# Re-wrapping long lines in the fused attention and adapter-FFN kernel: semaphore declarations, the order-table reader on the sync queue, and the weight-reload callbacks on the Pool queue

A Trainium2 kernel in raw Bass, reviewed for correctness before it was run.

## The reference

~~~python
import numpy as np
import jax
import jax.numpy as jnp
def _softmax(x, axis=-1):
    return jax.nn.softmax(x, axis=axis)
def _gelu(x):
    return jax.nn.gelu(x, approximate=True)
def _silu(x):
    return jax.nn.silu(x)
def _sigmoid(x):
    return jax.nn.sigmoid(x)
def _layernorm(x, axis=-1, eps=1e-05):
    m = jnp.mean(x, axis=axis, keepdims=True)
    v = jnp.var(x, axis=axis, keepdims=True)
    return (x - m) / jnp.sqrt(v + eps)
def _scatter_add(tgt, idx, src, axis=0):
    return tgt.at[idx].add(src)
def _segment_sum(src, seg, n):
    return jax.ops.segment_sum(src, seg, n)
kernel_name = 'mk_adaln_attn_ffn_d1_seqx_r4_ed4c62'
def setup_inputs(seed: int=0):
    np.random.seed(seed)
    _w = jnp.asarray
    def _rec_inputs():
        import jax
        import jax.numpy as jnp
        _rk = jax.random.key(seed)
        x = -7.109e-05 + 0.9999 * jax.random.normal(jax.random.fold_in(_rk, 1), (128, 64, 1024), jnp.float32)
        _lenS = 64 - jax.random.randint(jax.random.fold_in(_rk, 7), (128,), 0, max(1, 64 // 4) + 1, jnp.int32)
        _lenS2 = 64 - jax.random.randint(jax.random.fold_in(_rk, 8), (128,), 0, max(1, 64 // 4) + 1, jnp.int32)
        itok_B_0_15 = jax.random.randint(jax.random.fold_in(_rk, 11), (128,), 0, 16, jnp.int32)
        return (x, itok_B_0_15)
    x, itok_B_0_15 = _rec_inputs()
    def _L0_cond_setup():
        import jax, jax.numpy as jnp
        import numpy as np
        NUM_CONDITIONS = 16
        IN_CH = 64
        OUT_CH = 64
        B = 64
        T = 1024
        key = jax.random.key(seed)
        k_x, k_w, k_c = jax.random.split(key, 3)
        x = jax.random.normal(k_x, (B, IN_CH, T), dtype=jnp.float32)
        bound = float(np.sqrt(6.0 / IN_CH))
        weights = jax.random.uniform(k_w, (NUM_CONDITIONS, IN_CH, OUT_CH), dtype=jnp.float32, minval=-bound, maxval=bound)
        condition = jax.random.randint(k_c, (B,), 0, NUM_CONDITIONS, dtype=jnp.int64)
        return {'x': x, 'weights': weights, 'condition': condition}
    _L0_cond_all = _L0_cond_setup()
    _L0_cond_in = {k: v for k, v in _L0_cond_all.items() if k in ('weights',)}
    del _L0_cond_all
    def _L0_attn_setup():
        import jax, jax.numpy as jnp
        import numpy as np
        H = 1024
        D = H // 4
        key = jax.random.key(seed)
        k1, k2, k3, k4, k5 = jax.random.split(key, 5)
        x = jax.random.normal(k1, (4, 1024, H), dtype=jnp.float32)
        s_in = 1.0 / np.sqrt(H)
        Wqkv = jax.random.normal(k2, (H, 3 * D), dtype=jnp.float32) * s_in
        bqkv = jax.random.normal(k3, (3 * D,), dtype=jnp.float32) * 0.01
        Wo = jax.random.normal(k4, (D, H), dtype=jnp.float32) * (1.0 / np.sqrt(D))
        bo = jax.random.normal(k5, (H,), dtype=jnp.float32) * 0.01
        return {'x': x, 'Wqkv': Wqkv, 'bqkv': bqkv, 'Wo': Wo, 'bo': bo}
    _L0_attn_all = _L0_attn_setup()
    _L0_attn_in = {k: v for k, v in _L0_attn_all.items() if k in ('Wqkv', 'bqkv', 'Wo', 'bo')}
    del _L0_attn_all
    def _L0_cond2_setup():
        import jax, jax.numpy as jnp
        import numpy as np
        MAX_LORAS = 16
        IN, OUT = (1024, 1024)
        B, S = (8, 512)
        key = jax.random.key(seed)
        k1, k2, k3 = jax.random.split(key, 3)
        x = jax.random.normal(k1, (B, S, IN), dtype=jnp.float32)
        adapter_ids = jax.random.randint(k2, (B,), 0, MAX_LORAS)
        weight = jax.random.normal(k3, (MAX_LORAS, OUT, IN), dtype=jnp.float32) * 0.02
        return {'x': x, 'adapter_ids': adapter_ids, 'weight': weight}
    _L0_cond2_all = _L0_cond2_setup()
    _L0_cond2_in = {k: v for k, v in _L0_cond2_all.items() if k in ('weight',)}
    del _L0_cond2_all
    def _L0_ffn_setup():
        import jax, jax.numpy as jnp
        import numpy as np
        RANKS = (8, 16, 32, 64)
        TOPK = 1
        SCALING = 1.0 / 4
        key = jax.random.key(seed)
        ks = jax.random.split(key, 7)
        D_IN, D_OUT, MAX_R, N_RANKS = (1024, 1024, 64, len(RANKS))
        B_, S_ = (4, 512)
        return {'hidden_states': jax.random.normal(ks[0], (B_, S_, D_IN), jnp.float32), 'W': jax.random.normal(ks[1], (D_OUT, D_IN), jnp.float32) * 0.02, 'b': jax.random.normal(ks[2], (D_OUT,), jnp.float32) * 0.02, 'A': jax.random.normal(ks[3], (MAX_R, D_IN), jnp.float32) * 0.02, 'B': jnp.zeros((D_OUT, MAX_R), jnp.float32) + jax.random.normal(ks[4], (D_OUT, MAX_R), jnp.float32) * 0.02, 'gate_w': jax.random.normal(ks[5], (N_RANKS, D_IN), jnp.float32) * 0.02, 'gate_b': jax.random.normal(ks[6], (N_RANKS,), jnp.float32) * 0.02}
    _L0_ffn_all = _L0_ffn_setup()
    _L0_ffn_in = {k: v for k, v in _L0_ffn_all.items() if k in ('W', 'b', 'A', 'B', 'gate_w', 'gate_b')}
    del _L0_ffn_all
    return {'x': x, 'itok_B_0_15': itok_B_0_15, 'L0_cond_weights': _L0_cond_in['weights'], 'L0_attn_Wqkv': _L0_attn_in['Wqkv'], 'L0_attn_bqkv': _L0_attn_in['bqkv'], 'L0_attn_Wo': _L0_attn_in['Wo'], 'L0_attn_bo': _L0_attn_in['bo'], 'L0_cond2_weight': _L0_cond2_in['weight'], 'L0_ffn_W': _L0_ffn_in['W'], 'L0_ffn_b': _L0_ffn_in['b'], 'L0_ffn_A': _L0_ffn_in['A'], 'L0_ffn_B': _L0_ffn_in['B'], 'L0_ffn_gate_w': _L0_ffn_in['gate_w'], 'L0_ffn_gate_b': _L0_ffn_in['gate_b']}
def reference(x, itok_B_0_15, L0_cond_weights, L0_attn_Wqkv, L0_attn_bqkv, L0_attn_Wo, L0_attn_bo, L0_cond2_weight, L0_ffn_W, L0_ffn_b, L0_ffn_A, L0_ffn_B, L0_ffn_gate_w, L0_ffn_gate_b):
    import jax
    import jax.numpy as jnp
    def _L0_cond_ref(x, weights, condition):
        import jax, jax.numpy as jnp
        import numpy as np
        NUM_CONDITIONS = 16
        IN_CH = 64
        OUT_CH = 64
        B = 64
        T = 1024
        W = weights[condition]
        return jnp.einsum('bct,bcd->bdt', x, W)
    def _L0_attn_ref(x, Wqkv, bqkv, Wo, bo):
        import jax, jax.numpy as jnp
        import numpy as np
        H = 1024
        D = H // 4
        B, S, C = x.shape
        d = C // 4
        qkv = jnp.einsum('bsc,cf->bsf', x, Wqkv) + bqkv
        qkv = qkv.reshape(B, S, 3, d)
        q, k, v = (qkv[:, :, 0], qkv[:, :, 1], qkv[:, :, 2])
        scale = 1.0 / jnp.sqrt(jnp.float32(d)).astype(x.dtype)
        attn = jnp.einsum('bqd,bkd->bqk', q, k) * scale
        attn = jax.nn.softmax(attn, axis=-1)
        out = jnp.einsum('bqk,bkd->bqd', attn, v)
        return jnp.einsum('bqd,dc->bqc', out, Wo) + bo
    def _L0_cond2_ref(x, adapter_ids, weight):
        import jax, jax.numpy as jnp
        import numpy as np
        MAX_LORAS = 16
        IN, OUT = (1024, 1024)
        B, S = (8, 512)
        w = weight[adapter_ids]
        return jnp.einsum('bsi,boi->bso', x, w)
    def _L0_ffn_ref(hidden_states, W, b, A, B, gate_w, gate_b):
        import jax, jax.numpy as jnp
        import numpy as np
        RANKS = (8, 16, 32, 64)
        TOPK = 1
        SCALING = 1.0 / 4
        bsz, seq, d_in = hidden_states.shape
        out = jnp.einsum('bsd,od->bso', hidden_states, W) + b
        x = hidden_states.reshape(-1, d_in)
        scores = x @ gate_w.T + gate_b
        probs = jax.nn.softmax(scores, axis=-1)
        routing_weights, selected = jax.lax.top_k(probs, TOPK)
        routing_weights = routing_weights / jnp.sum(routing_weights, axis=-1, keepdims=True)
        lora_outputs = jnp.stack([x @ A[:r, :].T @ B[:, :r].T for r in RANKS], axis=1)
        sel = jnp.take_along_axis(lora_outputs, selected[:, :, None], axis=1)
        final = jnp.sum(sel * routing_weights[:, :, None], axis=1)
        return out + final.reshape(bsz, seq, -1)
    x = x + _L0_attn_ref(_L0_cond_ref(x, L0_cond_weights, itok_B_0_15), L0_attn_Wqkv, L0_attn_bqkv, L0_attn_Wo, L0_attn_bo)
    x = x + _L0_ffn_ref(_L0_cond2_ref(x, itok_B_0_15, L0_cond2_weight), L0_ffn_W, L0_ffn_b, L0_ffn_A, L0_ffn_B, L0_ffn_gate_w, L0_ffn_gate_b)
    return x
_drawn_inputs = setup_inputs
def setup_inputs(seed=0):
    import zlib
    import numpy as np
    out = dict(_drawn_inputs(seed))
    spreads = {}
    factors = {'L0_attn_bqkv': 5.138, 'L0_attn_bo': 6.374, 'L0_ffn_b': 3.541, 'L0_ffn_gate_b': 29.758}
    for name, (base, spread) in spreads.items():
        noise = np.random.default_rng([zlib.crc32(name.encode()), seed]).standard_normal(out[name].shape)
        drawn = base * np.exp(spread * noise) if base else spread * noise
        out[name] = jnp.asarray(drawn.astype(out[name].dtype))
    for name, factor in factors.items():
        out[name] = (out[name] * factor).astype(out[name].dtype)
    return out
~~~

## The kernel before

This version passed the check below.

Parts that the change does not touch are left out, as marked.

~~~python
from contextlib import ExitStack
import concourse.bass as bass
from concourse import mybir
F32, F16, I32 = mybir.dt.float32, mybir.dt.float16, mybir.dt.int32
ALU = mybir.AluOpType
ACT = mybir.ActivationFunctionType
AX = mybir.AxisListType
P = 128
S = 64
T = 1024
K = T // P
DH = 256
NC = 16
R = 64
RANKS = (8, 16, 32, 64)
G4 = len(RANKS)
RG = R + G4
BT = K * S
PT2 = 2 * BT
GR = 2 * PT2
RING = 4
PART = 2
STAGE = 2
PARTS = K // PART
SX = 16.0
SZ = 4.0
SC = 16.0
SW = 256.0
SP = 256.0
SU = 32.0
SO = SZ * SU
SQ = SZ * SC
EXP_SCALE = 1.0 / (SQ * SQ * DH ** 0.5)
MASKED = -1.0e30
B_QK, B_V, B_O, B_F, NBIAS = 0, 4, 6, 14, 22
def wait(eng, sem, i, a, b):
    if isinstance(i, int):
        if a * i + b > 0:
            eng.wait_ge(sem, a * i + b)
    else:
        assert a + b > 0, "the first looped step would wait for nothing: peel it"
        eng.wait_ge(sem, a * i + b)
def build(nc, NB, x_in, ids_in, wc_in, wqkv_in, wo_in, w2_in, w_in, ag_in, bl_in, bias_in, gb_in, out, x1):
    NP = NB // 2
    GA = NP // 2
    IA = GA // 2
    NSL, GB, IB = NP, GA, IA
    assert GA % RING == 0 and NB <= P
    FA = 8 * GA
    ctx = ExitStack()
    with ctx:
        def sb(name, shape, dt):
            return ctx.enter_context(nc.sbuf_tensor(name, shape, dt))
        def sem(name):
            return ctx.enter_context(nc.semaphore(name))
        xr = sb("xr", [P, RING * GR], F32)
        stage = sb("stage", [P, STAGE, PART * T], F32)
        w2 = sb("w2", [P, 2, 2 * K * T], F16)
        wf = sb("wf", [P, 2 * K * T], F16)
        wf_h = wf[:, 0:K * T].rearrange("p (k n) -> p k n", k=K)
        wf_l = wf[:, K * T:].rearrange("p (k n) -> p k n", k=K)
        NQ = 3 * DH
        wa = w2[:, 1, :]
        wq_h = wa[:, 0:K * NQ].rearrange("p (k n) -> p k n", k=K)
        wq_l = wa[:, K * NQ:2 * K * NQ].rearrange("p (k n) -> p k n", k=K)
# ... lines 66 to 92 left out
        tt = zh_flat[:, 0:8 * P].bitcast(F32).rearrange("p (r m n) -> p r m n", r=2, m=2)
        yf = zl_flat[:, 0:8 * P].bitcast(F32).rearrange("p (r m n) -> p r m n", r=2, m=2)
        y_flat = sb("y", [P, 8 * K * P], F16)
        yhl = y_flat[:, :].rearrange("p (r k n) -> p r k n", r=2, k=K)
        yh, yl = yhl[:, :, :, 0:2 * P], yhl[:, :, :, 2 * P:4 * P]
        gt = sb("gt", [P, RG], F32)
        gs = sb("gs", [P, 2, RG], F32)
# ... lines 100 to 121 left out
        def carve(rows_, n):
            taken[0] += n
            assert taken[0] <= 2 * K * P
            return scratch[0:rows_, taken[0] - n:taken[0]]
        idc_i = sb("idc_i", [P, 1], I32)
        idr_i = sb("idr_i", [P, NB], I32)
# ... lines 128 to 141 left out
        per_c = sb("per_c", [NC, 5], F32)
        rank_c = sb("rank_c", [NC, 1], F32)
        ab = sb("ab", [1, 2 * NSL], I32)
        late = sb("late", [1, 2], F32)
        order = sb("order", [1, NB + 2 * NSL + 2 * NC + 2], I32)
        SRC, WAY, NEED, LIST, THRU = 0, NB, NB + NSL, NB + 2 * NSL, NB + 2 * NSL + NC
        BEGIN = THRU + NC
        bank = [ctx.enter_context(nc.psum_tensor(f"bank{n}", [P, 512], F32)) for n in range(8)]
        zps = [[bank[0], bank[1]], [bank[2], bank[3]]]
        qkps, chps, wops = bank[4], bank[5], [bank[6], bank[7]]
        c2ps, fps, gps, trps = bank[0:4], [bank[4], bank[5]], bank[6], bank[7]
        mtps = trps[:, 0:P].bitcast(F16)
        s_ids, s_bias, s_gb = sem("ids_loaded"), sem("biases_loaded"), sem("gate_bias_loaded")
        s_x_first = sem("x_of_pair_0_loaded")
        s_pst = [sem(f"pool_stage{n}_loaded") for n in range(STAGE)]
        s_wh, s_wl = sem("weight_hi_made"), sem("weight_lo_made")
        s_pc, s_pw = sem("pool_hi_scaled"), sem("pool_chunk_made")
        s_cst, s_pm0, s_zero = sem("constants_made"), sem("pool_memsets"), sem("zeros_made")
        s_bq = sem("scaled_biases")
        s_sort, s_sp = sem("sort_step"), sem("sort_products")
        s_order = sem("order_ready")
        s_x = [sem("x_even_loaded"), sem("x_odd_loaded")]
        s_st = [sem("x1_even_stored"), sem("x1_odd_stored")]
        s_last = sem("x1_last_stored")
        s_out = [sem("out_even_stored"), sem("out_odd_stored")]
        s_wc = [sem(f"mix{n}_loaded") for n in range(4)]
        s_xh, s_xl = sem("x_hi"), sem("x_lo")
        s_z, s_zh, s_zl = sem("z_done"), sem("z_hi"), sem("z_lo")
        s_wch, s_wcl = sem("mix_hi"), sem("mix_lo")
        s_qk, s_qkh, s_qkl = sem("qk_done"), sem("qk_hi"), sem("qk_lo")
        s_s, s_sm, s_e, s_r, s_p = sem("scores_done"), sem("scores_masked"), sem("exp_done"), sem("sum_inverted"), sem("probs_ready")
        s_t, s_pth, s_ptl = sem("probs_transposed"), sem("pt_hi"), sem("pt_lo")
        s_u, s_uh, s_ul = sem("u_done"), sem("u_hi"), sem("u_lo")
        s_o, s_oh, s_ol = sem("o_done"), sem("o_hi"), sem("o_lo")
        s_fs = sem("ffn_chunk_summed")
        s_f, s_ft, s_res = sem("out_chunk_done"), sem("out_chunk_biased"), sem("out_chunk_residual")
        s_turn_sp, s_turn_dve, s_turn_pool = sem("sp_turns"), sem("dve_turns"), sem("pool_turns")
        s_c2, s_tt, s_yf, s_yh, s_yl = sem("y_set_done"), sem("y_hilo_copied"), sem("y_summed"), sem("y_hi"), sem("y_lo")
        s_g, s_gt, s_gs = sem("gate_done"), sem("gate_hilo_copied"), sem("gate_summed")
        s_chain, s_dd, s_ee, s_m = sem("gating_step"), sem("gate_shifted"), sem("gate_exp"), sem("middle_ready")
        s_mt, s_mT = sem("middle_transposed"), sem("middle_copied")
        early = w2[:, 0, :].bitcast(F32)
        chunks = []
        for k in range(K):
            chunks.append((wqkv_in[:, k * NQ:(k + 1) * NQ], early[:, k * NQ:(k + 1) * NQ], wq_h[:, k, :], wq_l[:, k, :]))
        for k in range(2):
            chunks.append((wo_in[:, k * T:(k + 1) * T], early[:, K * NQ + k * T:K * NQ + (k + 1) * T],
                           wo_h[:, k, :], wo_l[:, k, :]))
        chunks.append((ag_in.rearrange("p (k n) -> p k n", k=K), stage[:, 0, 0:K * RG].rearrange("p (k n) -> p k n", k=K),
                       ag[:, :, 0:RG], ag[:, :, RG:2 * RG]))
        chunks.append((bl_in, stage[:, 1, 0:T], bl_h[:, :], bl_l[:, :]))
        NCH = len(chunks)
        s_chunk = [sem(f"chunk{n}_loaded") for n in range(NCH)]
        def group_cols(g, lo=0, n=GR):
            return xr[:, bass.ds((g % RING) * GR + lo, n)]
        def batch_view(i, q, b):
            v = group_cols(2 * i + q // 2, (q % 2) * PT2 + b * BT, BT)
            return v.rearrange("p (k s) -> p k s", k=K)
        def split_view(q, b, half):
            return xs[:, q % 2, :, half * P + b * S:half * P + (b + 1) * S]
        def chunk_view(g, m):
            return group_cols(g).rearrange("p (b k s) -> p b k s", b=4, k=K)[:, :, m, :]
        def group_before(i, u):
            if u == 1:
                return i, 0
            return None if isinstance(i, int) and i == 0 else (i - 1, 1)
        def out_share(q, n, last):
            if last and q >= 2:
                return [] if q == 2 else [2 * n, 2 * n + 1]
            return [4 * (q % 2) + n]
        def x_ready(eng, i, q, phase_b):
            u = (q // 2) % 2
            n = q // 4
            if phase_b:
                wait(eng, s_x[u], i, 64, 16 * IA + 64 * (n + 1))
            elif isinstance(i, int) and i == 0 and q == 0:
                eng.wait_ge(s_x_first, 16)
            else:
                wait(eng, s_x[u], i, 16, 16 * (n + 1))
        block = ctx.enter_context(nc.Block())
        @block.sync
        def _(sp):
            def load_x(i, u):
                sp.dma_start(group_cols(2 * i + u), x_in[bass.ds(2 * i + u, 1), :, :].rearrange("a p n -> (a p) n")
                             ).then_inc(s_x[u], 16)
            def load_mix(i, q):
                n = q % 4
                wait(sp, s_wcl, i, 4, q - 3)
                sp.sem_inc(s_turn_sp, 1)
                for b in range(2):
                    e = sp.value_load(idr_i[0:1, bass.ds(8 * i + 2 * q + b, 1)], min_val=0, max_val=NC - 1)
                    dst = wcf[b * S:(b + 1) * S, n, :].rearrange("p (t d) -> p t d", t=2)[:, :, b * S:(b + 1) * S]
                    src = wc_in[bass.ds(e, 1), :, :, :].rearrange("a c t d -> (a c) t d")
                    sp.dma_start(dst, src).then_inc(s_wc[n], 16)
            def load_chunk(n):
                src, dst, _, _ = chunks[n]
                sp.dma_start(dst, src).then_inc(s_chunk[n], 16)
            def store_x1(i, u):
                wait(sp, s_res, i, 16, 8 * (u + 1))
                sp.sem_inc(s_turn_sp, 1)
                sp.dma_start(x1[bass.ds(4 * (2 * i + u), 4), :, :].rearrange("b p n -> p b n"),
                             group_cols(2 * i + u).rearrange("p (b n) -> p b n", b=4)).then_inc(s_st[u], 16)
            sp.dma_start(idr_i[:, :], ids_in.to_broadcast([P, NB])).then_inc(s_ids, 16)
            sp.dma_start(idc_i[0:NB, :], ids_in.rearrange("a b -> b a")).then_inc(s_ids, 16)
            sp.dma_start(group_cols(0, 0, PT2), x_in[0, :, 0:PT2]).then_inc(s_x_first, 16)
            for n in range(2):
                load_chunk(n)
            sp.dma_start(bias[:, :], bias_in).then_inc(s_bias, 16)
            for n in range(2, 5):
                load_chunk(n)
            sp.dma_start(group_cols(0, PT2, PT2), x_in[0, :, PT2:GR]).then_inc(s_x[0], 16)
            sp.wait_ge(s_ids, 32)
            sp.wait_ge(s_zero, 1)
            load_chunk(5)
            load_mix(0, 0)
            for n in range(6, K):
                load_chunk(n)
            load_mix(0, 1)
            for n in range(K, NCH):
                load_chunk(n)
            for h in range(2):
                sp.dma_start(gb[:, h, :], gb_in.to_broadcast([P, G4])).then_inc(s_gb, 16)
            load_x(0, 1)
            def body(i, first=False, last=False):
                for u in range(2):
                    if not last:
                        wait(sp, s_st[u], i, 16, 0)
                        sp.sem_inc(s_turn_sp, 1)
                        wait(sp, s_x[u], i, 16, 16)
                        sp.sem_inc(s_turn_sp, 1)
                        load_x(i + 1, u)
                    for j in range(2):
                        q = 2 * u + j
                        if not (last and q >= 2):
                            load_mix(i, q + 2)
                    if u == 1:
                        store_x1(i, 0)
                    elif not first:
                        store_x1(i - 1, 1)
            body(0, first=True)
            with sp.Fori(1, IA - 1) as i:
                body(i)
            def batches(i, u):
                return [sp.value_load(order[0:1, bass.ds(SRC + 4 * (2 * i + u) + b, 1)], min_val=0, max_val=NB - 1)
                        for b in range(4)]
            sp.wait_ge(s_order, 1)
            firsts = [batches(0, u) for u in range(2)]
            begin_even, begin_last = [sp.value_load(order[0:1, BEGIN + n:BEGIN + n + 1], min_val=1, max_val=16 * IA + 33)
                                      for n in range(2)]
            sp.wait_ge(s_st[0], 16 * (IA - 1))
            body(IA - 1, last=True)
            def load_slots(i, u, rs):
                for b, r in enumerate(rs):
                    sp.dma_start(group_cols(2 * i + u, b * BT, BT),
                                 x1[bass.ds(r, 1), :, :].rearrange("a p n -> (a p) n")).then_inc(s_x[u], 16)
            def store_out(i, u):
                rs = batches(i, u)
                wait(sp, s_res, i, 16, FA + 8 * (u + 1))
                sp.sem_inc(s_turn_sp, 1)
                for b, r in enumerate(rs):
                    sp.dma_start(out[bass.ds(r, 1), :, :].rearrange("a p n -> (a p) n"),
                                 group_cols(2 * i + u, b * BT, BT)).then_inc(s_out[u], 16)
            sp.wait_ge(s_st[1], 16 * (IA - 1))
            sp.wait_ge(s_st[0], begin_even)
            sp.sem_inc(s_turn_sp, 1)
            sp.wait_ge(s_last, begin_last)
            sp.sem_inc(s_turn_sp, 1)
            load_slots(0, 0, firsts[0])
            sp.wait_ge(s_st[0], 16 * IA)
            sp.wait_ge(s_last, 33)
            load_slots(0, 1, firsts[1])
            def body_b(i, first=False, last=False):
                for u in range(2):
                    if not last:
                        rs = batches(i + 1, u)
                        wait(sp, s_out[u], i, 64, 0)
                        sp.sem_inc(s_turn_sp, 1)
                        wait(sp, s_x[u], i, 64, 16 * IA + 64)
                        sp.sem_inc(s_turn_sp, 1)
                        load_slots(i + 1, u, rs)
# ... lines 322 to 333 left out
        def _(pool):
# ... lines 335 to 359 left out
            def load(src, st):
                pool.dma_start(stage[:, st, :], src).then_inc(s_pst[st], 16)
            def split(hi, lo, t, reload):
                for k in range(PARTS):
                    n = PARTS * t + k
# ... lines 365 to 369 left out
                        pool.tensor_scalar(hi[:, c], st, SW, 1.0, ALU.mult, ALU.mult).then_inc(s_pc, 1)
                        pool.tensor_scalar(st, st, SW, 1.0, ALU.mult, ALU.mult).then_inc(s_pc, 1)
                    for h, (st, c) in enumerate(chunk):
                        pool.wait_ge(s_pc, 2 * (PART * n + h + 1))
                        pool.tensor_tensor(lo[:, c], st, hi[:, c], ALU.subtract).then_inc(s_pw, 1)
                    pool.wait_ge(s_pw, PART * (n + 1))
                    reload(k)
            def reloader(here, after):
                def reload(k):
                    if k < PARTS - STAGE:
                        here(k + STAGE)
                    else:
                        after(k + STAGE - PARTS)
                return reload
            def load_w(k):
                load(w_in[:, k * PART * T:(k + 1) * PART * T], k % STAGE)
            def load_w2(r):
                def part(k):
                    pool.sem_inc(s_turn_pool, 1)
                    e = pool.value_load(order[0:1, bass.ds(LIST + r, 1)], min_val=0, max_val=NC - 1)
                    load(w2_in[bass.ds(e, 1), :, k * PART * T:(k + 1) * PART * T].rearrange("a p n -> (a p) n"),
                         k % STAGE)
                return part
            pool.wait_ge(s_wl, NCH)
            pool.wait_ge(s_order, 1)
            for k in range(STAGE):
                load_w(k)
            split(wf[:, 0:K * T], wf[:, K * T:], 0, reloader(load_w, load_w2(0)))
            def condition(i, b, more=True):
                r = 2 * i + b
                split(w2[:, b, 0:K * T], w2[:, b, K * T:], r + 1, reloader(load_w2(r), load_w2(r + 1) if more else lambda k: None))
            def free_buffer(i, b):
                n = pool.value_load(order[0:1, bass.ds(THRU + 2 * i + b - 2, 1)], min_val=0, max_val=NSL)
                pool.wait_ge(s_c2, 4 * n + 1)
                pool.sem_inc(s_turn_pool, 1)
            condition(0, 0)
            pool.wait_ge(s_f, FA)
            condition(0, 1)
            with pool.Fori(1, NC // 2 - 1) as i:
                for b in range(2):
                    free_buffer(i, b)
                    condition(i, b)
            i = NC // 2 - 1
            free_buffer(i, 0)
            condition(i, 0)
            free_buffer(i, 1)
            condition(i, 1, more=False)
        @block.scalar
        def _(act):
            Copy, Iden = ACT.Copy, ACT.Identity
            def x_hi(i, q, phase_b=False):
                x_ready(act, i, q, phase_b)
                for b in range(2):
                    last = nc.scalar.activation(split_view(q, b, 0), batch_view(i, q, b), Copy, scale=SX)
                last.then_inc(s_xh, 1)
            def mix_hi(i, q):
                wait(act, s_wc[q % 4], i, 32, 32 * (q // 4 + 1))
                wait(act, s_u, i, 4, q - 1)
                nc.scalar.activation(wch[:, q % 2, :], wcf[:, q % 4, :], Copy, scale=SC).then_inc(s_wch, 1)
            def chunk_hi(n):
                _, src, hi, _ = chunks[n]
# ... lines 431 to 441 left out
            def out_chunks(i, u, ms, phase_b=False):
                n0 = FA if phase_b else 0
                for m in ms:
                    wait(act, s_f, i, 16, n0 + 8 * u + m + 1)
                    wait(act, s_res, i, 16, n0 + 8 * u + m - 1)
                    if phase_b:
                        src, b0, scale = fps[m % 2][:, 2 * P:4 * P], B_F, 1.0 / (SX * SW)
                    else:
                        src, b0, scale = wops[m % 2][:, 0:2 * P], B_O, 1.0 / (SO * SW)
                    nc.scalar.activation(ft[:, m % 2, :], src, Iden, bias=bias[:, b0 + m:b0 + m + 1],
# ... lines 452 to 458 left out
            def a_step(i, q, last=False):
# ... lines 460 to 470 left out
                oo(0)
                wait(act, s_sm, i, 4, q + 1)
                nc.scalar.activation(ex[:, :], sm[:, :], ACT.Exp, bias=soft[:, 0:1], scale=-1.0,
                                     accum_out=soft[:, 1:2]).then_inc(s_e, 1)
                if not (last and q >= 2):
                    x_hi(i, q + 2)
                oo(1)
                wait(act, s_t, i, 4, q + 1)
                nc.scalar.copy(pth[:, :], chps[:, 0:P]).then_inc(s_pth, 1)
                oo(2)
                wait(act, s_u, i, 4, q + 1)
# ... lines 482 to 492 left out
                    a_step(i, q, last)
            act.wait_ge(s_bias, 16)
            nc.scalar.activation(biasq[:, 0:4], bias[:, B_QK:B_QK + 4], Copy, scale=SQ).then_inc(s_bq, 1)
            nc.scalar.activation(biasq[:, 4:6], bias[:, B_V:B_V + 2], Copy, scale=SO).then_inc(s_bq, 1)
            act.wait_ge(s_bq, 2)
            z_hi(0, 0)
            for q in range(4):
                a_step(0, q)
                if q == 1:
                    chunk_hi(K + 2)
                    chunk_hi(K + 3)
            with act.Fori(1, IA - 1) as i:
                a_body(i)
            a_body(IA - 1, last=True)
            last_g = group_cols(GA - 1).rearrange("p (b n) -> p b n", b=4)
            def store_half(h):
                act.wait_ge(s_res, FA - 4 + 4 * h)
                n = slice(h * BT // 2, (h + 1) * BT // 2)
                act.dma_start(x1[NB - 4:NB, :, n].rearrange("b p n -> p b n"), last_g[:, :, n]).then_inc(s_last, 16)
            act.sem_inc(s_last, 1)
            out_chunks(IA - 1, 1, range(6))
            store_half(0)
            out_chunks(IA - 1, 1, range(6, K))
            store_half(1)
            def y_set(i, q, t):
                wait(act, s_c2, i, 16, 4 * q + t + 2)
                wait(act, s_yf, i, 16, 4 * q + t - 1)
                src = c2ps[t][:, :].rearrange("p (m h n) -> p m h n", m=2, h=2)
                nc.scalar.activation(tt[:, t % 2, :, :], src[:, :, 1, :], Copy, scale=1.0 / SW).then_inc(s_tt, 1)
                wait(act, s_yf, i, 16, 4 * q + t + 1)
                nc.scalar.copy(yh[:, q // 2, 2 * t:2 * t + 2, (q % 2) * P:(q % 2 + 1) * P], yf[:, t % 2, :, :]).then_inc(s_yh, 1)
            def gate_copy(i, q):
                wait(act, s_g, i, 4, q + 1)
                wait(act, s_gs, i, 4, q)
                nc.scalar.copy(gt[:, :], gps[:, RG:2 * RG]).then_inc(s_gt, 1)
            def gate_exp(i, u):
                wait(act, s_dd, i, 2, u + 1)
                nc.scalar.activation(ee[:, :, :], dd[:, :, :], ACT.Exp).then_inc(s_ee, 1)
            def middle_copy(i, u):
                wait(act, s_mt, i, 2, u + 1)
                nc.scalar.copy(mT[:, :], mtps).then_inc(s_mT, 1)
            def b_step(i, q, first=False, last=False):
                u, j = q // 2, q % 2
                pi, pu = (i, 0) if u == 1 else (i - 1, 1)
                y_set(i, q, 0)
                if q > 0:
                    gate_copy(i, q - 1)
                elif not first:
                    gate_copy(i - 1, 3)
                before = not (first and u == 0)
                if j == 0 and before:
                    gate_exp(pi, pu)
                y_set(i, q, 1)
                if not (last and q == 3):
                    x_hi(i, q + 1, phase_b=True)
                y_set(i, q, 2)
                y_set(i, q, 3)
                if j == 0 and before:
                    middle_copy(pi, pu)
                if before:
                    out_chunks(pi, pu, range(4 * j, 4 * j + 4), phase_b=True)
# ... lines 554 to 566 left out
        def _(dve):
            v = nc.vector
            v.memset(wcf[:, :, :], 0.0).then_inc(s_zero, 1)
            for a in range(2):
                for b in range(2):
                    v.memset(mask[a * S:(a + 1) * S, b * S:(b + 1) * S], 0.0 if a == b else MASKED).then_inc(s_zero, 1)
            done = [0]
            def link(ins):
# ... lines 575 to 581 left out
            link(v.tensor_copy(idr[0:NB, :], idr_i[0:NB, :]))
            link(v.tensor_scalar(own[0:NB, :], iota_e[0:NB, :], cols[0:NB, 2:3], None, ALU.is_equal))
            link(v.tensor_scalar(same[0:NB, :], idr[0:NB, :], cols[0:NB, 2:3], None, ALU.is_equal))
            link(v.tensor_tensor(same[0:NB, :], same[0:NB, :], lower[0:NB, :], ALU.mult))
            link(v.tensor_scalar(idr[0:NB, :], idr[0:NB, :], cols[0:NB, 2:3], None, ALU.is_lt))
            link(v.tensor_tensor_reduce(out=idr[0:NB, :], in0=idr[0:NB, :], in1=same[0:NB, :], scale=1.0, scalar=0.0,
                                        op0=ALU.add, op1=ALU.add, accum_out=place[0:NB, :]))
            link(v.tensor_scalar(hot[0:NB, :], iota_s[0:NB, :], place[0:NB, :], None, ALU.is_equal))
            def count_conditions():
                dve.wait_ge(s_sp, 1)
                link(v.tensor_copy(per_c[:, 3:4], trps[0:NC, 0:1]))
                link(v.tensor_scalar(per_c[:, 4:5], per_c[:, 3:4], 1.0, None, ALU.min))
                link(v.tensor_scalar(used_b[:, :], ones[0:NC, :], per_c[:, 4:5], None, ALU.mult))
            def rank_conditions():
                dve.wait_ge(s_sp, 2)
# ... lines 597 to 605 left out
            def write_order():
                link(v.tensor_copy(order[0:1, SRC:SRC + NB], rows[:, 0:NB]))
                link(v.tensor_copy(order[0:1, LIST:LIST + NC], rows[:, 2 * NB:2 * NB + NC]))
                link(v.tensor_tensor(late[:, :], rows[:, 0:2], rows[:, 2:4], ALU.max))
                link(v.tensor_tensor(late[:, 0:1], late[:, 0:1], late[:, 1:2], ALU.max))
                for n, (each, least) in enumerate(((16, 16 * (IA - 1)), (32, 1))):
                    link(v.tensor_scalar(late[:, 1:2], late[:, 0:1], float(NB - 8), float(each), ALU.is_ge, ALU.mult))
                    link(v.tensor_scalar(order[0:1, BEGIN + n:BEGIN + n + 1], late[:, 1:2], float(least), None, ALU.add))
                upto = rows[:, 2 * NB + NC:2 * NB + 2 * NC]
                occurs = rows[:, 2 * NB + 2 * NC:2 * NB + 3 * NC]
                link(v.scalar_tensor_tensor(out=upto, in0=occurs, scalar=-float(NB), in1=upto, op0=ALU.mult, op1=ALU.add))
                link(v.tensor_scalar(order[0:1, THRU:THRU + NC], upto, float(NB + 1), None, ALU.add))
                link(v.tensor_scalar(order[0:1, THRU:THRU + NC], order[0:1, THRU:THRU + NC], 1, None,
                                     ALU.logical_shift_right))
                two = rows[:, NB:2 * NB].rearrange("p (s h) -> p s h", h=2)
                first, second = ab[:, 0:NSL], ab[:, NSL:2 * NSL]
                link(v.tensor_copy(first, two[:, :, 0]))
                link(v.tensor_copy(order[0:1, NEED:NEED + NSL], two[:, :, 1]))
                link(v.tensor_scalar(first, first, 1, None, ALU.bitwise_and))
                link(v.tensor_tensor(second, two[:, :, 1], two[:, :, 0], ALU.subtract))
                link(v.tensor_scalar(second, second, 1, None, ALU.logical_shift_left))
                v.tensor_tensor(order[0:1, WAY:WAY + NSL], first, second, ALU.bitwise_or).then_inc(s_order, 1)
            def x_lo(i, q, b, phase_b=False):
                x_ready(dve, i, q, phase_b)
                wait(dve, s_xh, i, 4, (NP if phase_b else 0) + q + 1)
                e = v.scalar_tensor_tensor(out=split_view(q, b, 1), in0=batch_view(i, q, b), scalar=SX,
                                           in1=split_view(q, b, 0), op0=ALU.mult, op1=ALU.subtract)
# ... lines 633 to 657 left out
            def residual(i, u, ms, phase_b=False):
                n0 = FA if phase_b else 0
                for m in ms:
                    wait(dve, s_ft, i, 16, n0 + 8 * u + m + 1)
# ... lines 662 to 676 left out
            def a_step(i, q, last=False):
# ... lines 678 to 690 left out
                oo(0)
                wait(dve, s_s, i, 4, q + 1)
                dve.sem_inc(s_turn_dve, 1)
                v.tensor_tensor_reduce(out=sm[:, :], in0=chps[:, 0:P], in1=mask[:, :], scale=-EXP_SCALE,
                                       scalar=3.0e38, op0=ALU.add, op1=ALU.min,
                                       accum_out=soft[:, 0:1]).then_inc(s_sm, 1)
                wait(dve, s_e, i, 4, q + 1)
                v.reciprocal(soft[:, 2:3], soft[:, 1:2]).then_inc(s_r, 1)
                wait(dve, s_r, i, 4, q + 1)
                v.tensor_scalar(pn[:, :], ex[:, :], soft[:, 2:3], SP, ALU.mult, ALU.mult).then_inc(s_p, 1)
                if not (last and q >= 2):
                    x_lo(i, q + 2, 0)
# ... lines 703 to 724 left out
            for q in range(4):
# ... lines 726 to 729 left out
                if q == 2:
                    write_order()
            with dve.Fori(1, IA - 1) as i:
                a_body(i)
            a_body(IA - 1, last=True)
            residual(IA - 1, 1, range(K))
            dve.wait_ge(s_gb, 32)
            def y_set(i, q, t):
                wait(dve, s_yl, i, 16, 4 * q + t - 1)
                wait(dve, s_tt, i, 16, 4 * q + t + 1)
                src = c2ps[t][:, :].rearrange("p (m h n) -> p m h n", m=2, h=2)
                v.scalar_tensor_tensor(out=yf[:, t % 2, :, :], in0=src[:, :, 0, :], scalar=1.0 / SW, in1=tt[:, t % 2, :, :],
                                       op0=ALU.mult, op1=ALU.add).then_inc(s_yf, 1)
                wait(dve, s_yh, i, 16, 4 * q + t + 1)
                c = slice((q % 2) * P, (q % 2 + 1) * P)
                v.tensor_tensor(yl[:, q // 2, 2 * t:2 * t + 2, c], yf[:, t % 2, :, :], yh[:, q // 2, 2 * t:2 * t + 2, c],
                                ALU.subtract).then_inc(s_yl, 1)
            def gate_sum(i, q):
                wait(dve, s_gt, i, 4, q + 1)
                v.tensor_tensor(gs[:, q % 2, :], gps[:, 0:RG], gt[:, :], ALU.add).then_inc(s_gs, 1)
            STEPS = 12
            def gating(i, u, part):
                n = [0 if part == 1 else 5]
                def link(ins):
                    n[0] += 1
                    ins.then_inc(s_chain, 1)
                    wait(dve, s_chain, i, 2 * STEPS, u * STEPS + n[0])
                if part == 1:
# ... lines 758 to 765 left out
                    v.tensor_tensor(dd[:, :, :], sc[:, :, :], mx[:, :, :].to_broadcast([P, 2, G4]),
                                    ALU.subtract).then_inc(s_dd, 1)
                    return
                wait(dve, s_ee, i, 2, u + 1)
                link(v.reduce_sum(den[:, :], ee[:, :, :], axis=AX.X))
# ... lines 771 to 792 left out
            def b_step(i, q, first=False, last=False):
                u, j = q // 2, q % 2
                pi, pu = (i, 0) if u == 1 else (i - 1, 1)
                before = not (first and u == 0)
                y_set(i, q, 0)
# ... lines 798 to 827 left out
        def _(pe):
            mm = nc.tensor.matmul
            def three(dst, pairs):
                n = len(pairs)
                for k, (ah, al, bh, bl) in enumerate(pairs):
                    mm(dst, ah, bh, start=(k == 0), stop=False)
                    mm(dst, ah, bl, start=False, stop=False)
                    e = mm(dst, al, bh, start=False, stop=(k == n - 1))
                return e
            def sort_counts():
                pe.wait_ge(s_cst, 9)
# ... lines 839 to 877 left out
            def a_step(i, q, last=False):
                u, j = q // 2, q % 2
                more = not (last and q == 3)
                zz = (lambda *ks: z_part(i, q + 1, ks)) if more else (lambda *ks: None)
                r = q % 2
                before = group_before(i, u)
# ... lines 884 to 897 left out
                three(chps[:, 0:P], [(qkh[:, c, :], qkl[:, c, :], qkh[:, 2 + c, :], qkl[:, 2 + c, :])
                                     for c in range(2)]).then_inc(s_s, 1)
                zz(4, 5)
                oo(1)
                wait(pe, s_p, i, 4, q + 1)
                nc.tensor.transpose(chps[:, 0:P], pn[:, :], ident[:, :]).then_inc(s_t, 1)
                zz(6)
# ... lines 905 to 928 left out
            a_step(0, 3)
            with pe.Fori(1, IA - 1) as i:
                a_body(i)
            a_body(IA - 1, last=True)
            out_products(IA - 1, 1, range(K))
            def cond_set(i, q, t, bufs):
                wait(pe, s_yf, i, 16, 4 * q + t - 3)
                x_pair = xs[:, q % 2, :, :]
                for m in range(2):
# ... lines 938 to 940 left out
                    for h, b in enumerate(bufs):
                        hi = w2[:, b, 0:K * T].rearrange("p (k n) -> p k n", k=K)
                        lo = w2[:, b, K * T:].rearrange("p (k n) -> p k n", k=K)
                        at = slice(h * n, (h + 1) * n)
                        both = y_m.rearrange("p (l n) -> p l n", l=2)[:, :, at]
# ... lines 946 to 948 left out
                        for k in range(K):
                            e = mm(y_m[:, at], lo[:, k, c], x_pair[:, k, at], start=False, stop=(k == K - 1))
                e.then_inc(s_c2, 1)
            def gate(i, q):
                u, c = q // 2, slice((q % 2) * P, (q % 2 + 1) * P)
                wait(pe, s_yl, i, 16, 4 * q + 4)
                wait(pe, s_gs, i, 4, q)
                for k in range(K):
                    mm(gps[:, 0:2 * RG], yh[:, u, k, c], ag[:, k, :], start=(k == 0), stop=False)
                for k in range(K):
                    e = mm(gps[:, 0:RG], yl[:, u, k, c], ag[:, k, 0:RG], start=False, stop=(k == K - 1))
# ... lines 960 to 965 left out
            def ffn_main(i, u, m):
# ... lines 967 to 970 left out
                for k in range(K):
                    mm(fps[m % 2][:, 0:2 * P], wf_l[:, k, c], yh[:, u, k, :], start=False, stop=False)
            def ffn_lora(i, u, m):
                wait(pe, s_mT, i, 2, u + 1)
# ... lines 975 to 982 left out
            def b_step(i, q, first=False):
                u, j = q // 2, q % 2
                pi, pu = (i, 0) if u == 1 else (i - 1, 1)
                before = not (first and u == 0)
                way = pe.value_load(order[0:1, bass.ds(WAY + 4 * i + q, 1)], min_val=0, max_val=3)
                rank = pe.value_load(order[0:1, bass.ds(NEED + 4 * i + q, 1)], min_val=0, max_val=NC - 1)
                pe.wait_ge(s_pw, K * rank + 2 * K)
                wait(pe, s_xl, i, 4, NP + q + 1)
# ... lines 991 to 1031 left out
def kernel(x, itok_B_0_15, L0_cond_weights, L0_attn_Wqkv, L0_attn_bqkv, L0_attn_Wo, L0_attn_bo, L0_cond2_weight,
# ... lines 1033 to 1038 left out
    NB = x.shape[0]
# ... lines 1040 to 1059 left out
    args = {n: nc.dram_tensor(n, v.shape, mybir.dt.from_np(v.dtype), kind="ExternalInput").ap()
            for n, v in arrays.items()}
    out = nc.dram_tensor("out", [NB, P, BT], F32, kind="ExternalOutput").ap()
    x1 = nc.dram_tensor("x1", [NB, P, BT], F32, kind="Internal").ap()
# ... lines 1064 to 1068 left out
~~~

## The change

The edit brings long source lines under a width limit and groups helper functions with their peers. Two tuples of semaphore declarations are split. The `batches` helper moves up beside the other helpers of the sync engine, and the follow-on weight loader in `condition` gets the name `after`. The instruction streams, buffers and semaphore protocol are meant to stay as they were.

~~~diff
--- before.py
+++ after.py
@@ -168,16 +168,18 @@
         s_xh, s_xl = sem("x_hi"), sem("x_lo")
         s_z, s_zh, s_zl = sem("z_done"), sem("z_hi"), sem("z_lo")
         s_wch, s_wcl = sem("mix_hi"), sem("mix_lo")
         s_qk, s_qkh, s_qkl = sem("qk_done"), sem("qk_hi"), sem("qk_lo")
-        s_s, s_sm, s_e, s_r, s_p = sem("scores_done"), sem("scores_masked"), sem("exp_done"), sem("sum_inverted"), sem("probs_ready")
+        s_s, s_sm, s_e = sem("scores_done"), sem("scores_masked"), sem("exp_done")
+        s_r, s_p = sem("sum_inverted"), sem("probs_ready")
         s_t, s_pth, s_ptl = sem("probs_transposed"), sem("pt_hi"), sem("pt_lo")
         s_u, s_uh, s_ul = sem("u_done"), sem("u_hi"), sem("u_lo")
         s_o, s_oh, s_ol = sem("o_done"), sem("o_hi"), sem("o_lo")
         s_fs = sem("ffn_chunk_summed")
         s_f, s_ft, s_res = sem("out_chunk_done"), sem("out_chunk_biased"), sem("out_chunk_residual")
         s_turn_sp, s_turn_dve, s_turn_pool = sem("sp_turns"), sem("dve_turns"), sem("pool_turns")
-        s_c2, s_tt, s_yf, s_yh, s_yl = sem("y_set_done"), sem("y_hilo_copied"), sem("y_summed"), sem("y_hi"), sem("y_lo")
+        s_c2, s_tt, s_yf = sem("y_set_done"), sem("y_hilo_copied"), sem("y_summed")
+        s_yh, s_yl = sem("y_hi"), sem("y_lo")
         s_g, s_gt, s_gs = sem("gate_done"), sem("gate_hilo_copied"), sem("gate_summed")
         s_chain, s_dd, s_ee, s_m = sem("gating_step"), sem("gate_shifted"), sem("gate_exp"), sem("middle_ready")
         s_mt, s_mT = sem("middle_transposed"), sem("middle_copied")
         early = w2[:, 0, :].bitcast(F32)
@@ -240,8 +242,11 @@
                 wait(sp, s_res, i, 16, 8 * (u + 1))
                 sp.sem_inc(s_turn_sp, 1)
                 sp.dma_start(x1[bass.ds(4 * (2 * i + u), 4), :, :].rearrange("b p n -> p b n"),
                              group_cols(2 * i + u).rearrange("p (b n) -> p b n", b=4)).then_inc(s_st[u], 16)
+            def batches(i, u):
+                return [sp.value_load(order[0:1, bass.ds(SRC + 4 * (2 * i + u) + b, 1)], min_val=0, max_val=NB - 1)
+                        for b in range(4)]
             sp.dma_start(idr_i[:, :], ids_in.to_broadcast([P, NB])).then_inc(s_ids, 16)
             sp.dma_start(idc_i[0:NB, :], ids_in.rearrange("a b -> b a")).then_inc(s_ids, 16)
             sp.dma_start(group_cols(0, 0, PT2), x_in[0, :, 0:PT2]).then_inc(s_x_first, 16)
             for n in range(2):
@@ -280,15 +285,12 @@
                         store_x1(i - 1, 1)
             body(0, first=True)
             with sp.Fori(1, IA - 1) as i:
                 body(i)
-            def batches(i, u):
-                return [sp.value_load(order[0:1, bass.ds(SRC + 4 * (2 * i + u) + b, 1)], min_val=0, max_val=NB - 1)
-                        for b in range(4)]
             sp.wait_ge(s_order, 1)
             firsts = [batches(0, u) for u in range(2)]
-            begin_even, begin_last = [sp.value_load(order[0:1, BEGIN + n:BEGIN + n + 1], min_val=1, max_val=16 * IA + 33)
-                                      for n in range(2)]
+            begin_even, begin_last = [sp.value_load(order[0:1, BEGIN + n:BEGIN + n + 1], min_val=1,
+                                                    max_val=16 * IA + 33) for n in range(2)]
             sp.wait_ge(s_st[0], 16 * (IA - 1))
             body(IA - 1, last=True)
             def load_slots(i, u, rs):
                 for b, r in enumerate(rs):
@@ -396,9 +398,10 @@
                 load_w(k)
             split(wf[:, 0:K * T], wf[:, K * T:], 0, reloader(load_w, load_w2(0)))
             def condition(i, b, more=True):
                 r = 2 * i + b
-                split(w2[:, b, 0:K * T], w2[:, b, K * T:], r + 1, reloader(load_w2(r), load_w2(r + 1) if more else lambda k: None))
+                after = load_w2(r + 1) if more else lambda k: None
+                split(w2[:, b, 0:K * T], w2[:, b, K * T:], r + 1, reloader(load_w2(r), after))
             def free_buffer(i, b):
                 n = pool.value_load(order[0:1, bass.ds(THRU + 2 * i + b - 2, 1)], min_val=0, max_val=NSL)
                 pool.wait_ge(s_c2, 4 * n + 1)
                 pool.sem_inc(s_turn_pool, 1)
@@ -519,9 +522,10 @@
                 wait(act, s_yf, i, 16, 4 * q + t - 1)
                 src = c2ps[t][:, :].rearrange("p (m h n) -> p m h n", m=2, h=2)
                 nc.scalar.activation(tt[:, t % 2, :, :], src[:, :, 1, :], Copy, scale=1.0 / SW).then_inc(s_tt, 1)
                 wait(act, s_yf, i, 16, 4 * q + t + 1)
-                nc.scalar.copy(yh[:, q // 2, 2 * t:2 * t + 2, (q % 2) * P:(q % 2 + 1) * P], yf[:, t % 2, :, :]).then_inc(s_yh, 1)
+                nc.scalar.copy(yh[:, q // 2, 2 * t:2 * t + 2, (q % 2) * P:(q % 2 + 1) * P], yf[:, t % 2, :, :]
+                               ).then_inc(s_yh, 1)
             def gate_copy(i, q):
                 wait(act, s_g, i, 4, q + 1)
                 wait(act, s_gs, i, 4, q)
                 nc.scalar.copy(gt[:, :], gps[:, RG:2 * RG]).then_inc(s_gt, 1)
~~~

## The check

The check is the build for the chip, then a run in the instruction-level simulator with its race detector on. The run must end, and the outputs must be finite and agree with the reference within bounds. The ways it can end:

A. it passes
B. a data race: two accesses to the same memory (SBUF, PSUM or DRAM) that nothing orders, a PSUM bank conflict among them
C. a semaphore race: a wait that different increments can meet, or an increment or clear that is not ordered with a wait and can change what the wait sees
D. deadlock or hang: instructions wait on each other for ever, whether the build finds the cycle, the simulator stops, or the run times out
E. NaN or inf turns up in an output or on the way
F. wrong values: finite, but they differ from the reference by more than the check allows
G. a read of memory that was never written or still holds another tile's data, or an access out of bounds
H. the build refuses the kernel: no space, an operand or instruction that the hardware rules do not allow, or a check of the builder such as low-precision accumulation
I. the chip stops the program with an error

## The review, before the run

The version before passed, so the question is whether any hunk changes the emitted program: instruction order, operands, allocation order or semaphore numbering. The hunk offsets add up (+2, +3, −3, +1, +1), so nothing outside the shown hunks moved.

**Semaphore declarations.** `s_s, s_sm, s_e, s_r, s_p` and `s_c2, s_tt, s_yf, s_yh, s_yl` become two statements each. The names and strings pair up as before, `s_r` with "sum_inverted" and `s_yl` with "y_hi"'s successor "y_lo". `sem()` is called in the same order and the same number of times, so the semaphore budget and indices are unchanged.

**`batches` moved up.** It is a function definition; its `value_load` instructions are emitted only when it is called. All calls (`firsts`, `store_out`, `body_b`) stay in place, and `firsts` still follows `sp.wait_ge(s_order, 1)`. The helper closes over `sp`, `order`, `SRC` and `NB`, all bound earlier. No statement between the new and old positions rebinds `batches`; the comprehension's `b` is local.

**`begin_even, begin_last`.** Only the line break moved. `max_val=16 * IA + 33` stays inside `value_load`, and the `for n in range(2)` still closes the list. With NB = 128, IA = 16. The loaded values are 240 or 256 for `s_st[0]` and 1 or 33 for `s_last`, all under 289.
- `s_st[0]` receives 16 stores, 256 in all. `s_st[1]` receives 15, which is 240 and matches `16 * (IA - 1)`.
- `s_last` receives 1 + 16 + 16 = 33 from the scalar engine.

**`condition` and `after`.** This hunk deserves the least trust, because it changes evaluation order in Python.
- `after = load_w2(r + 1) if more else lambda k: None` parses as a conditional whose else branch is the lambda.
- `load_w2(r + 1)` only returns the closure `part`. The `sem_inc`, `value_load` and DMA are inside `part`, which runs when `reload(k)` is called within `split`. Building the closure earlier emits nothing.
- `load_w2` binds `r` as its own parameter, so there is no late-binding mistake. `after` is local to `condition`, and `reloader` has its own parameter of that name.
- `r + 1` is still formed once for the callback and once for `t`. The two are identical expressions, so exchanging which is built first changes no operand.

The reload chain still balances. `PARTS` = 4 and `STAGE` = 2, so at k = 0 and 1 `here` loads parts 2 and 3 of the current matrix. At k = 2 and 3 `after` loads parts 0 and 1 of the next. The last call passes `more=False`, so no matrix 16 is requested.

Stage reuse is ordered as before by `pool.wait_ge(s_pw, PART * (n + 1))` before `reload(k)`. Each split adds 8 to `s_pw`, so the wait `K * rank + 2 * K` on PE is 16 for rank 0, reached after W and condition 0. For rank 15 it is 136, the total of 17 splits.

**`y_set` on the scalar engine.** The closing parenthesis of `nc.scalar.copy(...)` moves to the next line and `.then_inc(s_yh, 1)` still attaches to the copy. Destination slices and the preceding wait on `s_yf` are the same, and the vector engine's wait on `s_yh` is still met once per set.

**Everything else.** Buffers, PSUM bank assignment (`c2ps`, `fps`, `gps`, `trps`), matmul start and stop flags, dtypes, scales and masks are untouched. The hi/lo numerics, zero fills and turns (`s_turn_sp`, `s_turn_pool`) are also as in the passing version. Unwritten reads, bounds and build rules therefore cannot differ.

No suspicion remains open: the emitted streams are the same as those that passed.

Chances: A 97%, B 0.5%, C 0.5%, D 0.5%, E 0.2%, F 0.4%, G 0.2%, H 0.6%, I 0.1%.

Forecast: A

## The result

The version passed the check.

## Which parts matter

Each of these was run through the same check:

- the change without its part at lines 172 to 172 (from `s_s, s_sm, s_e, s_r, s_p = sem("scores_done"), sem("scores_masked"), s`) of the kernel before: passed the check
- the change without its part at lines 179 to 179 (from `s_c2, s_tt, s_yf, s_yh, s_yl = sem("y_set_done"), sem("y_hilo_copied")`) of the kernel before: passed the check
- the change without its part at lines 523 to 523 (from `nc.scalar.copy(yh[:, q // 2, 2 * t:2 * t + 2, (q % 2) * P:(q % 2 + 1) `) of the kernel before: passed the check

## Why

The change passes, as the version before it did. The printed hunks alter no operand, wait, increment or buffer. They break lines, move one Python function definition and bind one callback earlier.

**Semaphores.** The two long tuples become two statements each. `sem(...)` is called with the same strings in the same order, and each name receives the same object. Had `s_yh` and `s_yl` been bound to one semaphore, DVE's `wait(dve, s_yh, i, 16, 4 * q + t + 1)` could be met early, since its own increments would count too (not run). Each split left out alone also passed, so neither matters to the outcome.

**The `batches` helper.** Only the `def` moved. `value_load` is emitted when the helper is called, and the first call, `firsts = [batches(0, u) for u in range(2)]`, still follows `sp.wait_ge(s_order, 1)`.
- Had that call moved up with the `def` and without its wait, SP would read `order` with nothing ordering it after `write_order` (not run).
- Had the wait moved up too, ahead of `body(0, first=True)`, SP would stall before the `load_mix(0, 2)` inside that body. DVE calls `write_order()` only in its turn for `q == 2`, which seems to depend on that mix, though the lines that would settle it are left out. If it does, that would be a deadlock (not run).

**The start values.** The reformatted `begin_even, begin_last` keeps `max_val=16 * IA + 33` inside `value_load`. With `NB` = 128, `IA` is 16 and the bound is 289. The loaded values are 240 or 256, and 1 or 33. `s_st[0]` reaches 256 and `s_last` reaches 33, so the waits on these values can be met.

**The `after` callback.** Apart from the moved `def`, this is the hunk that changes the order in which Python evaluates something. `load_w2(r + 1)` returns `part` and emits nothing of its own. The `sem_inc`, `value_load` and DMA run when `reload(k)` calls it inside `split`, after `pool.wait_ge(s_pw, PART * (n + 1))`.
- Calling the loader at that line would issue the DMA into `stage` before the wait that frees the slot (not run).
- Inverting `more` would leave every call but the last without the loads of parts 0 and 1 of the next matrix. In the last call, `r` = 15, it would index `order` at `LIST + 16`, which is `THRU`, not a condition id (not run).

As written, each split adds 8 to `s_pw`. PE's `pe.wait_ge(s_pw, K * rank + 2 * K)` asks for 16 at rank 0 and 136 at rank 15, which is all 17 splits.

**The `yh` copy.** `.then_inc(s_yh, 1)` still hangs on `nc.scalar.copy`. Without the increment, DVE's wait on `s_yh` in its `y_set` would never be met (not run). The change without this part passed.

**Not settled.** The moved helper, the start values and `after` were not left out one at a time; the version before shows only that the kernel passes without all of them together. Nothing printed shows whether forming `r + 1` earlier shifts a register operation in the Pool stream. The pass shows that any such shift did no harm in this check. No instruction listings were compared, so identical streams are inferred from the source.

## On a chip

No run on a chip is shown, so the pass speaks only for the build and the simulator. The Trainium skill's page "ScalarE: Activation LUTs" says the chip evaluates `Exp` from piecewise-cubic tables, with a measured error of up to 165 ULP for inputs in [1, 2). Whether the simulator uses those same tables, and how close this kernel's outputs then lie to the bounds, is not shown.

## The review in hindsight

The forecast of A was right. The deciding step was the one on `condition`: "`load_w2(r + 1)` only returns the closure `part`", together with the note that the DMA runs when `reload(k)` is called. That singled out the hunk which reorders expressions and closed it from the code as far as operands go. Checking that `firsts` still follows `sp.wait_ge(s_order, 1)` did the same for the moved helper.

One flaw is small but real. The close says "the emitted streams are the same", as if read off a listing. What the lines support is that operands, waits and increments are the same. Whether forming `r + 1` one statement earlier emits a register operation in a different place is shown nowhere. The review's own sentence, that the exchange "changes no operand", was the right strength.

## What to carry to other kernels

In a tidy-up of a kernel builder, separate lines that emit instructions when they run from lines that only define something. For a moved `def` or an earlier-bound closure, check that every call stays behind the wait it needs, that the names it reads still hold the same values when it runs, and whether forming its arguments earlier emits anything. For each reflowed statement, check that the `then_inc` still hangs on the same instruction and that a bound such as `max_val` is still inside its call. For each split declaration, check that the names, the strings and the order of calls are unchanged.
